# A change to a kernel

A Trainium2 kernel in raw Bass. Each change is traced through the code before it is run; then its result is given, and at the end why.

## The inputs

From the reference program:

~~~python
kernel_name = 'mk_cond_resid_d4_seqx_r4_8ca259'
~~~

The reference program's inputs, by name, type and shape:

~~~text
x: float32 [64, 64, 512]
itok_B_0_3: int32 [64]
itok_B_0_6: int32 [64]
itok_B_0_7: int32 [64]
itok_B_1_198: int32 [64]
L0_cond_W_base: float32 [512, 512]
L0_cond_Wt: float32 [512, 512]
L0_cond_A: float32 [4, 16, 512]
L0_cond_B_w: float32 [4, 512, 16]
L0_cond_Wp: float32 [512, 512]
L0_cond_scaling: float32 [4]
L1_cond_W: float32 [512, 512]
L1_cond_A: float32 [8, 16, 512]
L1_cond_Bm: float32 [8, 512, 16]
L1_cond_scalings: float32 [8]
L2_cond_weights: float32 [8, 64, 64]
L3_cond_weights: float32 [200, 64, 64]
~~~

## The kernel

This version passes the check below. Parts that the changes do not touch are left out, as marked.

~~~python
from contextlib import ExitStack
import concourse.bass as bass
from concourse import mybir
ALU = mybir.AluOpType
ACT = mybir.ActivationFunctionType
F32 = mybir.dt.float32
F32R = mybir.dt.float32r
I32 = mybir.dt.int32
PART = 128
BATCH = 64
SEQ = 64
D = 512
RANK = 16
E0 = 4
E1 = 8
E2 = 8
E3 = 200
KC = D // PART
PAIRS = BATCH * SEQ // PART
QUAD = 4
QUADS = PAIRS // QUAD
R0 = E0 * RANK
R1 = E1 * RANK
T0_ROWS = E1 * R0
ZR = 4 * RANK
def p_slot(i):
    return QUAD * (i & 1)
def wait(eng, sem, value):
    if not isinstance(value, int) or value > 0:
        eng.wait_ge(sem, value)
# ... lines 31 to 38 stand in the diff
        ident = sb("ident", [PART, PART])
        ident2 = sb("ident2", [PART, SEQ])
        owner = sb("owner", [PART, E1])
        ids = sb("ids", [PART, 4, BATCH], I32)
        code_part = sb("code_part", [1, 3, BATCH], I32)
        ef_code = sb("ef_code", [1, PAIRS], I32)
        g_code = sb("g_code", [1, QUADS], I32)
# ... lines 46 to 55 stand in the diff
        b1_sb = sb("b1_sb", [PART, E1, KC, RANK])
# ... lines 57 to 93 stand in the diff
        p_ps = ctx.enter_context(nc.psum_tensor("p_ps", [PART, D], F32))
        bank = [y_ps[0][:, 0:D], y_ps[0][:, D:], y_ps[1][:, 0:D], y_ps[1][:, D:],
                o_ps[0][:, :], o_ps[1][:, :], z_ps[:, :], p_ps[:, :]]
# ... lines 97 to 109 stand in the diff
        setup_act = sem("setup_act")
        setup_dve = sem("setup_dve")
        table_out = sem("table_out")
        iota_set, code_step, code_set, rows_set = sem("iota_set"), sem("code_step"), sem("code_set"), sem("rows_set")
        w2_placed = sem("w2_placed")
        p_done, ph_set, pl_set = sem("p_done"), sem("ph_set"), sem("pl_set")
        x_in = [sem(f"x_in{h}") for h in range(2)]
        xh_set, xl_set = sem("xh_set"), sem("xl_set")
        y_done, yh_set, yl_set = sem("y_done"), sem("yh_set"), sem("yl_set")
        rest_set = sem("rest_set")
        u_placed = sem("u_placed")
        z_done, zh_set, zl_set = sem("z_done"), sem("zh_set"), sem("zl_set")
        v_in = [sem(f"v_in{u}") for u in range(QUAD)]
        o_done, o_set = sem("o_done"), sem("o_set")
        o_out = [sem(f"o_out{h}") for h in range(2)]
# ... lines 125 to 151 stand in the diff
                             x_rows[:, bass.ds(QUAD * i + 2 * h, 2), :]).then_inc(x_in[h], 16)
            def store(i, h):
                sp.wait_ge(o_set, QUAD * i + 2 * h + 2)
                sp.dma_start(out_rows[:, bass.ds(QUAD * i + 2 * h, 2), :],
                             o_sb[:, 2 * h:2 * h + 2, :]).then_inc(o_out[h], 16)
            for h in range(2):
                load(0, h)
            sp.wait_ge(code_set, 1)
            def fetch_v(i, u):
                wait(sp, o_done, QUAD * (i - 1) + u + 1)
                code = sp.value_load(ef_code[0:1, bass.ds(QUAD * i + u, 1)], min_val=0, max_val=(E0 * E1) ** 2 - 1)
                for b in range(2):
                    ef = (code >> (5 * b)) & (E0 * E1 - 1)
                    f = (code >> (5 * b + 2)) & (E1 - 1)
                    for part, row in ((0, ef * RANK), (1, f * RANK + T0_ROWS)):
                        to = 32 * b + 16 * part
                        sp.dma_start(v_sel[u][to:to + RANK, :, :].rearrange("p h d -> p (h d)").bitcast(F32),
                                     v_table[bass.ds(row, RANK), :]).then_inc(v_in[u], 16)
            sp.wait_ge(setup_dve, DVE_DONE["v1_low"])
            sp.dma_start(v_table[T0_ROWS:, :],
                         v1_parts[:, :, :].rearrange("p h d -> p (h d)").bitcast(F32)).then_inc(table_out, 16)
            for n in range(E1 // 2):
                sp.wait_ge(setup_dve, DVE_DONE[f"t0_{n}_low"])
# ... lines 175 to 181 stand in the diff
                for h in range(2):
                    if not last:
                        load(i + 1, h)
# ... lines 185 to 189 left out
            with sp.Fori(1, QUADS - 1) as i:
                turn(i)
            turn(QUADS - 1, last=True)
            for h in range(2):
                sp.wait_ge(o_out[h], 16 * QUADS)
        @block.gpsimd
        def _(pool):
            nc.gpsimd.iota(lane[:, :], pattern=[[0, PAIRS]], base=0, channel_multiplier=1).then_inc(iota_set, 1)
            nc.gpsimd.memset(ident[:, :], 0.0).then_inc(ones_set, 1)
            nc.gpsimd.memset(owner[:, :], 1.0).then_inc(ones_set, 1)
            pool.wait_ge(ones_set, 2)
            nc.gpsimd.affine_select(out=ident[:, :], in_=ident[:, :], compare_op=ALU.not_equal, fill=1.0,
                                    base=0, pattern=[[-1, PART]], channel_multiplier=1).then_inc(ident_set, 1)
            nc.gpsimd.affine_select(out=owner[:, :], in_=owner[:, :], compare_op=ALU.is_ge, fill=0.0,
                                    base=0, pattern=[[-RANK, E1]], channel_multiplier=1).then_inc(ones_set, 1)
            pool.wait_ge(ones_set, 3)
            nc.gpsimd.affine_select(out=owner[:, :], in_=owner[:, :], compare_op=ALU.is_ge, fill=0.0,
                                    base=RANK - 1, pattern=[[RANK, E1]], channel_multiplier=-1).then_inc(ident_set, 1)
            for t in w2_diag:
# ... lines 209 to 222 stand in the diff
                    for part, e in ((0, (code >> (5 * b)) & (E0 - 1)), (1, ((code >> (5 * b + 2)) & (E1 - 1)) + E0)):
                        col = 32 * b + 16 * part
                        nc.gpsimd.tensor_copy(
# ... lines 226 to 231 stand in the diff
                place_u(0, u)
            def turn(i, last=False):
                for u in range(QUAD):
                    if not (last and u >= 2):
                        pool.wait_ge(z_done, QUAD * i + u + 1)
                        place_u(i + (u + 2) // QUAD, (u + 2) % QUAD)
            turn(0)
            with pool.Fori(1, QUADS - 1) as i:
                turn(i)
# ... lines 241 to 252 stand in the diff
            def read(name, dst, src):
# ... lines 254 to 277 stand in the diff
                wait(act, y_done, QUAD * i + u - 1)
                nc.scalar.activation(xh[u % 2][:, :], x_raw[:, u, :], ACT.Copy).then_inc(xh_set, 1)
            def high_y(i, u):
# ... lines 281 to 283 left out
                nc.scalar.activation(yh[u % 2][:, :, :],
                                     y_ps[u % 2][:, :].rearrange("p (k h t) -> p h k t", k=KC, h=2)[:, 0],
                                     ACT.Copy).then_inc(yh_set, 1)
            def high_p(i):
                act.wait_ge(p_done, i + 1)
                wait(act, y_done, QUAD * (i - 1))
                for b in range(2):
                    rows = slice(SEQ * b, SEQ * b + SEQ)
                    nc.scalar.activation(p_mix[rows, bass.ds(p_slot(i), QUAD), 0, rows],
                                         p_ps[rows, 0:QUAD * SEQ].rearrange("p (n d) -> p n d", d=SEQ),
                                         ACT.Copy).then_inc(ph_set, 1)
            def copy_out(i, u):
                act.wait_ge(o_done, QUAD * i + u + 1)
                wait(act, o_out[u // 2], 16 * i)
                nc.scalar.activation(o_sb[:, u, :], o_ps[u % 2][:, :], ACT.Copy).then_inc(o_set, 1)
            def step(i, u, last):
# ... lines 300 to 304 left out
                for b in range(2):
                    rows, toks = slice(ZR // 2 * b, ZR // 2 * b + ZR // 2), slice(SEQ * b, SEQ * b + SEQ)
                    nc.scalar.activation(zh[u % 2][rows, toks], z_ps[rows, toks], ACT.Copy).then_inc(zh_set, 1)
                if not (last and u >= QUAD - 2):
                    split_x(i, u + 2)
# ... lines 310 to 319 stand in the diff
            with act.Fori(1, QUADS - 1) as i:
                for u in range(QUAD):
                    step(i, u, False)
# ... lines 323 to 325 left out
        def _(dve):
            def link(ins):
                steps[0] += 1
# ... lines 329 to 334 stand in the diff
                half = slice(SEQ * b, SEQ * b + SEQ)
                link(nc.vector.tensor_scalar(lane64[half, :], lane[half, :], float(-SEQ * b), None, ALU.add))
                last = nc.vector.scalar_tensor_tensor(
                    out=w3_rows[half, :], in0=ids[half, 3, :].rearrange("p (j b) -> p b j", b=2)[:, b],
                    scalar=float(SEQ), in1=lane64[half, :], op0=ALU.mult, op1=ALU.add)
# ... lines 340 to 342 left out
            link(nc.vector.scalar_tensor_tensor(out=code_part[:, 0, :], in0=ids[0:1, 1, :], scalar=float(E0),
                                                in1=ids[0:1, 0, :], op0=ALU.mult, op1=ALU.add))
            ef = code_part[:, 0, :].rearrange("p (j b) -> p b j", b=2)
            link(nc.vector.scalar_tensor_tensor(out=ef_code[:, :], in0=ef[:, 1], scalar=float(E0 * E1),
                                                in1=ef[:, 0], op0=ALU.mult, op1=ALU.add))
            src, n, step_of = ids[0:1, 2, :], BATCH // 2, float(E2)
            for to in (code_part[:, 1, 0:BATCH // 2], code_part[:, 2, 0:BATCH // 4], g_code[:, :]):
                two = src.rearrange("p (j b) -> p b j", b=2)
                last = nc.vector.scalar_tensor_tensor(out=to, in0=two[:, 1], scalar=step_of, in1=two[:, 0],
                                                      op0=ALU.mult, op1=ALU.add)
                src, step_of = to, step_of * step_of
                if to.shape[1] > QUADS:
# ... lines 355 to 418 stand in the diff
                wait(dve, y_done, QUAD * i + u - 1)
                nc.vector.tensor_tensor(xl[u % 2][:, :], x_raw[:, u, :], xh[u % 2][:, :].bitcast(F32),
                                        ALU.subtract).then_inc(xl_set, 1)
            def low_y(i, u):
# ... lines 423 to 426 left out
                rest = y_rest[u % 2][:, :].rearrange("p (k t) -> p k t", k=KC)
                nc.vector.tensor_tensor(rest, y[:, 0], yh[u % 2][:, :, :].bitcast(F32),
                                        ALU.subtract).then_inc(rest_set, 1)
                dve.wait_ge(rest_set, QUAD * i + u + 1)
                nc.vector.tensor_tensor(yl[u % 2][:, :, :], y[:, 1], rest, ALU.add).then_inc(yl_set, 1)
            def low_p(i):
                dve.wait_ge(ph_set, 2 * (i + 1))
                wait(dve, y_done, QUAD * (i - 1))
                for b in range(2):
                    rows = slice(SEQ * b, SEQ * b + SEQ)
                    now = p_mix[rows, bass.ds(p_slot(i), QUAD), :, rows].rearrange("p n h d -> p h n d")
                    nc.vector.tensor_tensor(now[:, 1],
                                            p_ps[rows, 0:QUAD * SEQ].rearrange("p (n d) -> p n d", d=SEQ),
# ... lines 440 to 446 stand in the diff
            def place_w2(i):
                wait(dve, p_done, i)
                code = dve.value_load(g_code[0:1, bass.ds(i, 1)], min_val=0, max_val=E2 ** (2 * QUAD) - 1)
                for u in range(QUAD):
                    for b in range(2):
                        g = (code >> (3 * (2 * u + b))) & (E2 - 1)
                        rows = slice(SEQ * b, SEQ * b + SEQ)
                        nc.vector.tensor_copy(w2_diag[u][rows, rows],
                                              w2T[rows, bass.ds(g, 1), :].rearrange("p a c -> p (a c)")
                                              ).then_inc(w2_placed, 1)
            def step(i, u, last):
# ... lines 458 to 464 left out
                for b in range(2):
                    rows, toks = slice(ZR // 2 * b, ZR // 2 * b + ZR // 2), slice(SEQ * b, SEQ * b + SEQ)
                    nc.vector.tensor_tensor(zl[u % 2][rows, toks], z_ps[rows, toks],
                                            zh[u % 2][rows, toks].bitcast(F32), ALU.subtract).then_inc(zl_set, 1)
                if not (last and u >= QUAD - 2):
                    split_x(i, u + 2)
                if u == 1 and not last:
# ... lines 472 to 482 stand in the diff
            with dve.Fori(1, QUADS - 1) as i:
                for u in range(QUAD):
                    step(i, u, False)
            for u in range(QUAD):
                step(QUADS - 1, u, True)
# ... lines 488 to 504 stand in the diff
                                               w1_sb[:, o, PART * k:PART * k + PART], ident[:, :])
                last.then_inc(setup_ps, 1)
            pe.wait_ge(wp_in, 16)
            for s in range(KC):
                for o in range(KC):
                    last = nc.tensor.transpose(bank_of(f"wpT_{s}")[:, PART * o:PART * o + PART],
                                               wp_sb[:, o, s::KC], ident[:, :])
                last.then_inc(setup_ps, 1)
            pe.wait_ge(a1_in, 16)
            free_bank("a1T")
            for k in range(KC):
# ... lines 516 to 584 stand in the diff
                wait(pe, pl_set, 2 * i)
                for u in range(QUAD):
                    last = mm(p_ps[:, SEQ * u:SEQ * u + SEQ], w2_diag[u][:, :],
                              w3_all[:, bass.ds(QUAD * i + u, 1), :].rearrange("p a d -> p (a d)"), True, True)
                last.then_inc(p_done, 1)
            def mix(i, u):
                i, u = i + u // QUAD, u % QUAD
                pe.wait_ge(xl_set, QUAD * i + u + 1)
                wait(pe, yl_set, QUAD * i + u - 1)
                if u == 0:
                    pe.wait_ge(pl_set, 2 * (i + 1))
                both = p_mix[:, bass.ds(p_slot(i) + u, 1), :, :].rearrange("p a h d -> p (a h d)")
                for k in range(KC):
                    at = 2 * PART * k
                    cols = slice(PART * k, PART * k + PART)
                    mm(y_ps[u % 2][:, at:at + 2 * PART], xh[u % 2][:, cols], both, True, False)
                    last = mm(y_ps[u % 2][:, at:at + PART], xl[u % 2][:, cols],
                              p_mix[:, bass.ds(p_slot(i) + u, 1), 0, :].rearrange("p a d -> p (a d)"), False, True)
                last.then_inc(y_done, 1)
            def step(i, u, last):
                if u == 1 and not last:
                    token_mix(i + 1)
                if not (last and u == QUAD - 1):
                    mix(i, u + 1)
# ... lines 609 to 612 left out
                z = z_ps[0:ZR, 0:PART]
                for k in range(KC):
                    mm(z, u_sel[n][:, 0, k, :], yh[n][:, k, :], k == 0, False)
                    mm(z, u_sel[n][:, 0, k, :], yl[n][:, k, :], False, False)
                    done = mm(z, u_sel[n][:, 1, k, :], yh[n][:, k, :], False, k == KC - 1)
# ... lines 618 to 634 stand in the diff
                for u in range(QUAD):
                    step(i, u, False)
# ... lines 637 to 656 left out
~~~

## The check

Each version is built for the chip and then run in the instruction-level simulator with its race detector on. The run must end, and the outputs must be finite and agree with the reference within bounds. A version can fail by a data race, a semaphore race, a deadlock, NaN or inf, wrong values, a read of memory that it has not written, or a refusal by the build. The simulator fills memory that was never written with NaN and refuses most reads of bytes that still belong to an earlier tile.

## Change 1, to the kernel above

~~~diff
--- before.py
+++ after.py
@@ -31,8 +31,8 @@
 def build(nc, x, e0_ids, e1_ids, e2_ids, e3_ids, w_base, w_t, a0, b0, w_p, s0, w1, a1, b1, s1, w2, w3, out):
     ctx = ExitStack()
     with ctx:
-        def sb(name, shape, dt=F32):
-            return ctx.enter_context(nc.sbuf_tensor(name, shape, dt))
+        def sb(name, shape, dt=F32, of=ctx):
+            return of.enter_context(nc.sbuf_tensor(name, shape, dt))
         def sem(name):
             return ctx.enter_context(nc.semaphore(name))
         v_table = nc.dram_tensor("v_table", [T0_ROWS + R1, 2 * D], F32, kind="Internal").ap()
@@ -46,10 +46,33 @@
         lane = sb("lane", [PART, PAIRS], I32)
         lane64 = sb("lane64", [PART, PAIRS], I32)
         w3_rows = sb("w3_rows", [PART, PAIRS], I32)
-        wb_sb = sb("wb_sb", [PART, KC, D])
-        wt_sb = sb("wt_sb", [PART, KC, D])
-        wp_sb = sb("wp_sb", [PART, KC, D])
-        w1_sb = sb("w1_sb", [PART, KC, D])
+        first = ExitStack()
+        w1_sb = sb("w1_sb", [PART, KC, D], of=first)
+        wp_sb = sb("wp_sb", [PART, KC, D], of=first)
+        first.close()
+        t0_parts = sb("t0_parts", [PART, E1 // 2, 2, D], F32R, of=first)
+        first.close()
+        o_sb = sb("o_sb", [PART, QUAD, D])
+        yh = [sb(f"yh{n}", [PART, KC, PART], F32R) for n in range(2)]
+        yl = [sb(f"yl{n}", [PART, KC, PART], F32R) for n in range(2)]
+        second = ExitStack()
+        wb_sb = sb("wb_sb", [PART, KC, D], of=second)
+        wt_sb = sb("wt_sb", [PART, KC, D], of=second)
+        second.close()
+        xh = [sb(f"xh{n}", [PART, D], F32R) for n in range(2)]
+        xl = [sb(f"xl{n}", [PART, D], F32R) for n in range(2)]
+        y_rest = [sb(f"y_rest{n}", [PART, D]) for n in range(2)]
+        u_sel = [sb(f"u_sel{n}", [PART, 2, KC, ZR], F32R) for n in range(2)]
+        third = ExitStack()
+        wpT = sb("wpT", [PART, 2, KC, D], F32R, of=third)
+        third.close()
+        g01 = sb("g01", [PART, 2, KC, D], F32R)
+        fourth = ExitStack()
+        wt = sb("wt", [PART, 2, KC, D], F32R, of=fourth)
+        fourth.close()
+        v_sel = [sb(f"v_sel{u}", [PART, 2, D], F32R) for u in range(QUAD)]
+        wb = sb("wb", [PART, 2, KC, D], F32R)
+        g1 = sb("g1", [PART, 2, KC, D], F32R)
         a0_sb = sb("a0_sb", [R0, D])
         a1_sb = sb("a1_sb", [PART, D])
         b0_sb = sb("b0_sb", [PART, E0, KC, RANK])
@@ -57,37 +80,29 @@
         s0_sb = sb("s0_sb", [PART, E0])
         s1_sb = sb("s1_sb", [PART, E1])
         w2_sb = sb("w2_sb", [PART, E2 // 2, SEQ])
-        b0_by = sb("b0_by", [PART, KC, E0, RANK])
+        b0_by = sb("b0_by", [PART, 2, KC, E0, RANK], F32R)
+        b0_now = sb("b0_now", [PART, KC, E0, RANK])
         b1_by = sb("b1_by", [PART, KC, E1, RANK])
-        g1 = sb("g1", [PART, KC, D])
-        wpT = sb("wpT", [PART, KC, D])
-        a0T = sb("a0T", [PART, KC, R0])
-        a1T = sb("a1T", [PART, KC, R1])
-        v0T = sb("v0T", [PART, KC, 2, R0])
+        a0T = sb("a0T", [PART, 2, KC, R0], F32R)
+        a1T = sb("a1T", [PART, 2, KC, R1], F32R)
+        v0 = sb("v0", [R0, D])
+        v0T = sb("v0T", [PART, 2, KC, 2, R0], F32R)
+        u0T = sb("u0T", [R0, D])
+        gu1T = sb("gu1T", [PART, D])
         v1 = sb("v1", [PART, D])
         v1_parts = sb("v1_parts", [PART, 2, D], F32R)
-        cross = sb("cross", [PART, E1, R0])
+        cross_all = sb("cross_all", [PART, E1, R0])
+        cross = sb("cross", [PART, 2, E1, R0], F32R)
         v0g1 = sb("v0g1", [PART, D])
         t0_sum = sb("t0_sum", [PART, 2, D])
-        t0_parts = sb("t0_parts", [PART, E1 // 2, 2, D], F32R)
-        gh = sb("gh", [PART, KC, D], F32R)
-        gl = sb("gl", [PART, KC, D], F32R)
         u_tab = sb("u_tab", [PART, 2, KC, E0 + E1, RANK], F32R)
         w2T = sb("w2T", [PART, E2, SEQ])
         w3_all = sb("w3_all", [PART, PAIRS, SEQ])
         p_mix = sb("p_mix", [PART, 2 * QUAD, 2, PART], F32R)
         w2_diag = [sb(f"w2_diag{u}", [PART, PART]) for u in range(QUAD)]
         x_raw = sb("x_raw", [PART, QUAD, D])
-        xh = [sb(f"xh{n}", [PART, D], F32R) for n in range(2)]
-        xl = [sb(f"xl{n}", [PART, D], F32R) for n in range(2)]
-        yh = [sb(f"yh{n}", [PART, KC, PART], F32R) for n in range(2)]
-        yl = [sb(f"yl{n}", [PART, KC, PART], F32R) for n in range(2)]
-        y_rest = [sb(f"y_rest{n}", [PART, D]) for n in range(2)]
-        u_sel = [sb(f"u_sel{n}", [PART, 2, KC, ZR], F32R) for n in range(2)]
         zh = [sb(f"zh{n}", [PART, PART], F32R) for n in range(2)]
         zl = [sb(f"zl{n}", [PART, PART], F32R) for n in range(2)]
-        v_sel = [sb(f"v_sel{u}", [PART, 2, D], F32R) for u in range(QUAD)]
-        o_sb = sb("o_sb", [PART, QUAD, D])
         y_ps = [ctx.enter_context(nc.psum_tensor(f"y_ps{n}", [PART, 2 * D], F32)) for n in range(2)]
         o_ps = [ctx.enter_context(nc.psum_tensor(f"o_ps{n}", [PART, D], F32)) for n in range(2)]
         z_ps = ctx.enter_context(nc.psum_tensor("z_ps", [PART, D], F32))
@@ -97,13 +112,13 @@
         ones_set = sem("ones_set")
         ident_set = sem("ident_set")
         ident2_set = sem("ident2_set")
-        zero_set = sem("zero_set")
+        zero_set, v_zero = sem("zero_set"), sem("v_zero")
         ids_in = sem("ids_in")
         a1_in, w1_in, wb_in = sem("a1_in"), sem("w1_in"), sem("wb_in")
         a0_in, wt_in, wp_in = sem("a0_in"), sem("wt_in"), sem("wp_in")
         b0_in, b1_in, w2_in = sem("b0_in"), sem("b1_in"), sem("w2_in")
-        w3_in = sem("w3_in")
-        wb_plus = sem("wb_plus")
+        w3_in = [sem(f"w3_in{n}") for n in range(2)]
+        w1_plus, wb_plus = sem("w1_plus"), sem("wb_plus")
         b_scaled = sem("b_scaled")
         w3_plus = sem("w3_plus")
         setup_ps = sem("setup_ps")
@@ -125,27 +140,30 @@
         x_rows = x.rearrange("(n b) s d -> n (b s) d", b=2).rearrange("n p d -> p n d")
         out_rows = out.rearrange("(n b) s d -> n (b s) d", b=2).rearrange("n p d -> p n d")
         w3_flat = w3.rearrange("e c d -> (e c) d")
-        ORDER = ["g1_0", "g1_1", "g1_2", "g1_3", "wpT_0", "wpT_1", "wpT_2", "wpT_3",
-                 "a1T", "v1", "v0T", "cross", "v0g1", "t0_0", "t0_1", "t0_2", "t0_3",
-                 "w2T", "a0T", "u0", "gu1", "g01_0", "g01_1", "g01_2", "g01_3"]
-        ACT_STEPS = ["g1_0", "g1_1", "g1_2", "g1_3", "wpT_0", "wpT_1", "wpT_2", "wpT_3",
-                     "a1T", "v1", "v1_high", "v0g1", "t0_0_high", "t0_1_high", "t0_2_high", "t0_3_high",
-                     "u0", "gu1", "g01_0", "g01_1", "g01_2", "g01_3"]
-        DVE_STEPS = ["g1_0", "g1_1", "g1_2", "g1_3", "v1_low", "v0T", "cross",
+        ORDER = {"g1_0": 0, "g1_1": 1, "g1_2": 2, "g1_3": 3, "wpT_0": 4, "wpT_1": 5, "wpT_2": 6, "wpT_3": 7,
+                 "a1T": 0, "a0T": 1, "w2T": 2, "v1": 3, "v0": 4, "gu1T": 5, "v0T": 6, "u0T": 7,
+                 "v0g1": 0, "cross": 1, "gu1": 2, "u0": 3, "t0_0": 4, "t0_1": 5, "t0_2": 6, "t0_3": 7,
+                 "g01_0": 4, "g01_1": 5, "g01_2": 6, "g01_3": 2}
+        ACT_STEPS = ["g1_0", "g1_1", "g1_2", "g1_3", "wb_high", "wpT_0", "wpT_1", "wpT_2", "wpT_3",
+                     "a1T", "a0T", "b0_high", "v1", "v1_high", "wt_high", "v0", "gu1T", "v0T", "u0T",
+                     "v0g1", "cross_high", "gu1", "u0", "t0_0_high", "t0_1_high", "t0_2_high", "t0_3_high",
+                     "g01_0", "g01_1", "g01_2", "g01_3"]
+        DVE_STEPS = ["b0_low", "g1_0", "g1_1", "g1_2", "g1_3", "wb_low", "wpT_0", "wpT_1", "wpT_2", "wpT_3",
+                     "a1T", "a0T", "w2T_0", "w2T", "v1_low", "wt_low", "v0T", "cross", "cross_low", "gu1", "u0",
                      "t0_0", "t0_1", "t0_0_low", "t0_2", "t0_1_low", "t0_3", "t0_2_low", "t0_3_low",
-                     "w2T_0", "w2T", "a0T", "u0", "gu1", "g01_0", "g01_1", "g01_2", "g01_3"]
+                     "g01_0", "g01_1", "g01_2", "g01_3"]
         ACT_DONE = {name: n + 1 for n, name in enumerate(ACT_STEPS)}
         DVE_DONE = {name: n + 1 for n, name in enumerate(DVE_STEPS)}
         place = {name: n for n, name in enumerate(ORDER)}
         def bank_of(name):
-            return bank[place[name] % 8]
+            return bank[ORDER[name]]
         block = ctx.enter_context(nc.Block())
         @block.sync
         def _(sp):
             sp.dma_start(w1_sb[:, :, :], w1.rearrange("(c p) d -> p c d", p=PART)).then_inc(w1_in, 16)
             sp.dma_start(wp_sb[:, :, :], w_p.rearrange("(c p) d -> p c d", p=PART)).then_inc(wp_in, 16)
+            sp.dma_start(wb_sb[:, :, :], w_base.rearrange("(c p) d -> p c d", p=PART)).then_inc(wb_in, 16)
             sp.dma_start(wt_sb[:, :, :], w_t.rearrange("(c p) d -> p c d", p=PART)).then_inc(wt_in, 16)
-            sp.dma_start(wb_sb[:, :, :], w_base.rearrange("(c p) d -> p c d", p=PART)).then_inc(wb_in, 16)
             def load(i, h):
                 wait(sp, xl_set, QUAD * (i - 1) + 2 * h + 2)
                 sp.dma_start(x_raw[:, 2 * h:2 * h + 2, :],
@@ -175,7 +193,7 @@
                 sp.dma_start(v_table[PART * n:PART * n + PART, :],
                              t0_parts[:, n, :, :].rearrange("p h d -> p (h d)").bitcast(F32)).then_inc(table_out, 16)
             sp.wait_ge(table_out, 16 * (1 + E1 // 2))
-            sp.wait_ge(zero_set, 13)
+            sp.wait_ge(v_zero, QUAD)
             for u in range(QUAD):
                 fetch_v(0, u)
             def turn(i, last=False):
@@ -209,14 +227,12 @@
                 nc.gpsimd.memset(t[:, :], 0.0).then_inc(zero_set, 1)
             for t in zh + zl:
                 nc.gpsimd.memset(t[:, :].bitcast(F32), 0.0).then_inc(zero_set, 1)
-            for t in v_sel:
-                nc.gpsimd.memset(t[:, :, :].bitcast(F32), 0.0).then_inc(zero_set, 1)
             nc.gpsimd.memset(p_mix[:, :, :, :].bitcast(F32), 0.0).then_inc(zero_set, 1)
             pool.wait_ge(rows_set, 1)
             for j in range(PAIRS):
                 pool.indirect_dma_start(
                     out=w3_all[:, j, :], out_offset=None, in_=w3_flat,
-                    in_offset=bass.IndirectOffsetOnAxis(ap=w3_rows[:, j:j + 1], axis=0)).then_inc(w3_in, 16)
+                    in_offset=bass.IndirectOffsetOnAxis(ap=w3_rows[:, j:j + 1], axis=0)).then_inc(w3_in[min(j // QUAD, 1)], 16)
             def place_u(i, u):
                 code = pool.value_load(ef_code[0:1, bass.ds(QUAD * i + u, 1)], min_val=0, max_val=(E0 * E1) ** 2 - 1)
                 for b in range(2):
@@ -226,6 +242,9 @@
                             u_sel[u % 2][:, :, :, col:col + RANK],
                             u_tab[:, :, :, bass.ds(e, 1), :].rearrange("p h k a r -> p h k (a r)")
                         ).then_inc(u_placed, 1)
+            pool.wait_ge(setup_ps, place["u0T"] + 1)
+            for t in v_sel:
+                nc.gpsimd.memset(t[:, :, :].bitcast(F32), 0.0).then_inc(v_zero, 1)
             pool.wait_ge(code_set, 1)
             pool.wait_ge(setup_dve, DVE_DONE["gu1"])
             for u in range(2):
@@ -241,12 +260,12 @@
             turn(QUADS - 1, last=True)
         @block.scalar
         def _(act):
-            for n, t in enumerate((e0_ids, e1_ids, e2_ids, e3_ids)):
-                act.dma_start(ids[:, n, :], t.partition_broadcast(PART)).then_inc(ids_in, 16)
             act.dma_start(b0_sb[:, :, :, :], b0.rearrange("e (p s) r -> p e s r", s=KC)).then_inc(b0_in, 16)
             act.dma_start(s0_sb[:, :], s0.partition_broadcast(PART)).then_inc(b0_in, 16)
             act.dma_start(b1_sb[:, :, :, :], b1.rearrange("e (p s) r -> p e s r", s=KC)).then_inc(b1_in, 16)
             act.dma_start(s1_sb[:, :], s1.partition_broadcast(PART)).then_inc(b1_in, 16)
+            for n, t in enumerate((e0_ids, e1_ids, e2_ids, e3_ids)):
+                act.dma_start(ids[:, n, :], t.partition_broadcast(PART)).then_inc(ids_in, 16)
             act.dma_start(a1_sb[:, :], a1.rearrange("f r d -> (f r) d")).then_inc(a1_in, 16)
             act.dma_start(a0_sb[:, :], a0.rearrange("e r d -> (e r) d")).then_inc(a0_in, 16)
             act.dma_start(w2_sb[:, :, :], w2.rearrange("(n g) c d -> (g c) n d", g=2)).then_inc(w2_in, 16)
@@ -254,24 +273,36 @@
                 act.wait_ge(setup_ps, place[name] + 1)
                 nc.scalar.activation(dst, src, ACT.Copy).then_inc(setup_act, 1)
             for k in range(KC):
-                read(f"g1_{k}", g1[:, k, :], bank_of(f"g1_{k}"))
-            for k in range(KC):
-                read(f"wpT_{k}", wpT[:, k, :], bank_of(f"wpT_{k}"))
-            read("a1T", a1T[:, :, :].rearrange("p k r -> p (k r)"), bank_of("a1T"))
+                read(f"g1_{k}", g1[:, 0, k, :], bank_of(f"g1_{k}"))
+            act.wait_ge(wb_plus, KC)
+            nc.scalar.activation(wb[:, 0, :, :], wb_sb[:, :, :], ACT.Copy).then_inc(setup_act, 1)
+            for k in range(KC):
+                read(f"wpT_{k}", wpT[:, 0, k, :], bank_of(f"wpT_{k}"))
+            read("a1T", a1T[:, 0, :, :].rearrange("p k r -> p (k r)"), bank_of("a1T"))
+            read("a0T", a0T[:, 0, :, :].rearrange("p k r -> p (k r)"), bank_of("a0T")[:, 0:KC * R0])
+            act.wait_ge(b_scaled, 1)
+            nc.scalar.activation(b0_by[:, 0, :, :, :], b0_now[:, :, :, :], ACT.Copy).then_inc(setup_act, 1)
             read("v1", v1[:, :].rearrange("p (n s) -> p s n", s=KC),
                  bank_of("v1").rearrange("p (s n) -> p s n", s=KC))
             act.wait_ge(setup_act, ACT_DONE["v1"])
             nc.scalar.activation(v1_parts[:, 0, :], v1[:, :], ACT.Copy).then_inc(setup_act, 1)
+            act.wait_ge(wt_in, 16)
+            nc.scalar.activation(wt[:, 0, :, :], wt_sb[:, :, :], ACT.Copy).then_inc(setup_act, 1)
+            read("v0", v0[:, :], bank_of("v0")[0:R0, :])
+            read("gu1T", gu1T[:, :], bank_of("gu1T"))
+            read("v0T", v0T[:, 0, :, :, :], bank_of("v0T")[:, 0:KC * R0].rearrange("p (k r) -> p k r", k=KC)
+                 .unsqueeze(2).to_broadcast([PART, KC, 2, R0]))
+            read("u0T", u0T[:, :], bank_of("u0T")[0:R0, :])
             read("v0g1", v0g1[:, :], bank_of("v0g1"))
+            act.wait_ge(setup_dve, DVE_DONE["cross"])
+            nc.scalar.activation(cross[:, 0, :, :], cross_all[:, :, :], ACT.Copy).then_inc(setup_act, 1)
+            read("gu1", u_tab[:, 0, :, E0:, :].rearrange("p k e r -> p k (e r)"),
+                 bank_of("gu1").rearrange("p (k r) -> p k r", k=KC))
+            read("u0", u_tab[:, 0, :, 0:E0, :].rearrange("p k e r -> p k (e r)"),
+                 bank_of("u0")[:, 0:KC * R0].rearrange("p (k r) -> p k r", k=KC))
             for n in range(E1 // 2):
                 act.wait_ge(setup_dve, DVE_DONE[f"t0_{n}"])
                 nc.scalar.activation(t0_parts[:, n, 0, :], t0_sum[:, n % 2, :], ACT.Copy).then_inc(setup_act, 1)
-            read("u0", u_tab[:, 0, :, 0:E0, :].rearrange("p k e r -> p k (e r)"),
-                 bank_of("u0")[:, 0:KC * R0].rearrange("p (k r) -> p k r", k=KC))
-            read("gu1", u_tab[:, 0, :, E0:, :].rearrange("p k e r -> p k (e r)"),
-                 bank_of("gu1").rearrange("p (k r) -> p k r", k=KC))
-            for k in range(KC):
-                read(f"g01_{k}", gh[:, k, :], bank_of(f"g01_{k}"))
             def split_x(i, u):
                 i, u = i + u // QUAD, u % QUAD
                 act.wait_ge(x_in[u // 2], 16 * (i + 1))
@@ -310,10 +341,14 @@
                 if u == 1 and not last:
                     high_p(i + 1)
                 copy_out(i, u)
-            act.wait_ge(zero_set, 13)
+            act.wait_ge(zero_set, 9)
+            act.wait_ge(setup_dve, DVE_DONE["wt_low"])
             high_p(0)
             split_x(0, 0)
             split_x(0, 1)
+            for k in range(KC):
+                read(f"g01_{k}", g01[:, 0, k, :], bank_of(f"g01_{k}"))
+            act.wait_ge(table_out, 16 * (1 + E1 // 2))
             high_y(0, 0)
             for u in range(QUAD):
                 step(0, u, False)
@@ -329,6 +364,11 @@
                 ins.then_inc(code_step, 1)
                 dve.wait_ge(code_step, steps[0])
             steps = [0]
+            dve.wait_ge(ident_set, 1)
+            dve.wait_ge(w1_in, 16)
+            for k in range(KC):
+                blk = w1_sb[:, k, PART * k:PART * k + PART]
+                nc.vector.tensor_tensor(blk, blk, ident[:, :], ALU.add).then_inc(w1_plus, 1)
             dve.wait_ge(ids_in, 64)
             dve.wait_ge(iota_set, 1)
             for b in range(2):
@@ -355,64 +395,63 @@
                     link(last)
             last.then_inc(code_set, 1)
             dve.wait_ge(ident_set, 2)
-            for b in range(2):
-                half = slice(SEQ * b, SEQ * b + SEQ)
-                nc.vector.tensor_copy(ident2[half, :], ident[half, half]).then_inc(ident2_set, 1)
-            def read(name, dst, src, in1, op):
-                dve.wait_ge(setup_ps, place[name] + 1)
-                nc.vector.tensor_tensor(dst, src, in1, op).then_inc(setup_dve, 1)
-            for k in range(KC):
-                dve.wait_ge(setup_act, ACT_DONE[f"g1_{k}"])
-                blk = slice(PART * k, PART * k + PART)
-                read(f"g1_{k}", g1[:, k, blk], bank_of(f"g1_{k}")[:, blk], ident[:, :], ALU.add)
-            for (b_in, b_sb, b_by, s_sb, n) in ((b0_in, b0_sb, b0_by, s0_sb, E0), (b1_in, b1_sb, b1_by, s1_sb, E1)):
+            for (b_in, b_sb, b_by, s_sb, n) in ((b0_in, b0_sb, b0_now, s0_sb, E0), (b1_in, b1_sb, b1_by, s1_sb, E1)):
                 dve.wait_ge(b_in, 32)
                 nc.vector.tensor_tensor(b_by[:, :, :, :].rearrange("p s e r -> p e s r"), b_sb[:, :, :, :],
                                         s_sb[:, :].unsqueeze(2).unsqueeze(3).to_broadcast([PART, n, KC, RANK]),
                                         ALU.mult).then_inc(b_scaled, 1)
-            dve.wait_ge(setup_act, ACT_DONE["v1_high"])
-            nc.vector.tensor_tensor(v1_parts[:, 1, :], v1[:, :], v1_parts[:, 0, :].bitcast(F32),
-                                    ALU.subtract).then_inc(setup_dve, 1)
-            dve.wait_ge(setup_ps, place["v0T"] + 1)
-            nc.vector.tensor_copy(v0T[:, :, :, :],
-                                  bank_of("v0T")[:, 0:KC * R0].rearrange("p (k r) -> p k r", k=KC).unsqueeze(2)
-                                  .to_broadcast([PART, KC, 2, R0])).then_inc(setup_dve, 1)
-            read("cross", cross[:, :, :], bank_of("cross")[:, 0:R0].unsqueeze(1).to_broadcast([PART, E1, R0]),
-                 owner[:, :].unsqueeze(2).to_broadcast([PART, E1, R0]), ALU.mult)
+            def read(name, dst, src, in1, op):
+                dve.wait_ge(setup_ps, place[name] + 1)
+                nc.vector.tensor_tensor(dst, src, in1, op).then_inc(setup_dve, 1)
+            def low(dst, src, high, ready):
+                dve.wait_ge(setup_act, ACT_DONE[ready])
+                nc.vector.tensor_tensor(dst, src, high.bitcast(F32), ALU.subtract).then_inc(setup_dve, 1)
+            def read_low(name, dst, src, high):
+                dve.wait_ge(setup_act, ACT_DONE[name])
+                read(name, dst, src, high.bitcast(F32), ALU.subtract)
+            for b in range(2):
+                half = slice(SEQ * b, SEQ * b + SEQ)
+                nc.vector.tensor_copy(ident2[half, :], ident[half, half]).then_inc(ident2_set, 1)
+            low(b0_by[:, 1, :, :, :], b0_now[:, :, :, :], b0_by[:, 0, :, :, :], "b0_high")
+            for k in range(KC):
+                read_low(f"g1_{k}", g1[:, 1, k, :], bank_of(f"g1_{k}"), g1[:, 0, k, :])
             dve.wait_ge(wb_in, 16)
             for k in range(KC):
                 blk = wb_sb[:, k, PART * k:PART * k + PART]
                 nc.vector.tensor_tensor(blk, blk, ident[:, :], ALU.add).then_inc(wb_plus, 1)
+            low(wb[:, 1, :, :], wb_sb[:, :, :], wb[:, 0, :, :], "wb_high")
+            for k in range(KC):
+                read_low(f"wpT_{k}", wpT[:, 1, k, :], bank_of(f"wpT_{k}"), wpT[:, 0, k, :])
+            read_low("a1T", a1T[:, 1, :, :].rearrange("p k r -> p (k r)"), bank_of("a1T"),
+                     a1T[:, 0, :, :].rearrange("p k r -> p (k r)"))
+            read_low("a0T", a0T[:, 1, :, :].rearrange("p k r -> p (k r)"), bank_of("a0T")[:, 0:KC * R0],
+                     a0T[:, 0, :, :].rearrange("p k r -> p (k r)"))
+            w2_bank = bank_of("w2T")[0:SEQ, :].rearrange("p (g c) -> p g c", c=SEQ)
+            eye = ident[0:SEQ, 0:SEQ].unsqueeze(1).to_broadcast([SEQ, E2, SEQ])
+            for b in range(2):
+                read("w2T", w2T[SEQ * b:SEQ * b + SEQ, :, :], w2_bank, eye, ALU.add)
+            low(v1_parts[:, 1, :], v1[:, :], v1_parts[:, 0, :], "v1_high")
+            low(wt[:, 1, :, :], wt_sb[:, :, :], wt[:, 0, :, :], "wt_high")
+            read_low("v0T", v0T[:, 1, :, :, :], bank_of("v0T")[:, 0:KC * R0].rearrange("p (k r) -> p k r", k=KC)
+                     .unsqueeze(2).to_broadcast([PART, KC, 2, R0]), v0T[:, 0, :, :, :])
+            read("cross", cross_all[:, :, :], bank_of("cross")[:, 0:R0].unsqueeze(1).to_broadcast([PART, E1, R0]),
+                 owner[:, :].unsqueeze(2).to_broadcast([PART, E1, R0]), ALU.mult)
+            low(cross[:, 1, :, :], cross_all[:, :, :], cross[:, 0, :, :], "cross_high")
+            read_low("gu1", u_tab[:, 1, :, E0:, :].rearrange("p k e r -> p k (e r)"),
+                     bank_of("gu1").rearrange("p (k r) -> p k r", k=KC),
+                     u_tab[:, 0, :, E0:, :].rearrange("p k e r -> p k (e r)"))
+            read_low("u0", u_tab[:, 1, :, 0:E0, :].rearrange("p k e r -> p k (e r)"),
+                     bank_of("u0")[:, 0:KC * R0].rearrange("p (k r) -> p k r", k=KC),
+                     u_tab[:, 0, :, 0:E0, :].rearrange("p k e r -> p k (e r)"))
             dve.wait_ge(setup_act, ACT_DONE["v0g1"])
-            def t0_low(n):
-                dve.wait_ge(setup_act, ACT_DONE[f"t0_{n}_high"])
-                nc.vector.tensor_tensor(t0_parts[:, n, 1, :], t0_sum[:, n % 2, :],
-                                        t0_parts[:, n, 0, :].bitcast(F32), ALU.subtract).then_inc(setup_dve, 1)
             for n in range(E1 // 2):
                 if n >= 2:
                     dve.wait_ge(setup_dve, DVE_DONE[f"t0_{n - 2}_low"])
                 read(f"t0_{n}", t0_sum[:, n % 2, :], bank_of(f"t0_{n}"), v0g1[:, :], ALU.add)
                 if n > 0:
-                    t0_low(n - 1)
-            t0_low(E1 // 2 - 1)
-            w2_bank = bank_of("w2T")[0:SEQ, :].rearrange("p (g c) -> p g c", c=SEQ)
-            eye = ident[0:SEQ, 0:SEQ].unsqueeze(1).to_broadcast([SEQ, E2, SEQ])
-            for b in range(2):
-                read("w2T", w2T[SEQ * b:SEQ * b + SEQ, :, :], w2_bank, eye, ALU.add)
-            dve.wait_ge(setup_ps, place["a0T"] + 1)
-            nc.vector.tensor_copy(a0T[:, :, :].rearrange("p k r -> p (k r)"),
-                                  bank_of("a0T")[:, 0:KC * R0]).then_inc(setup_dve, 1)
-            dve.wait_ge(setup_act, ACT_DONE["u0"])
-            read("u0", u_tab[:, 1, :, 0:E0, :].rearrange("p k e r -> p k (e r)"),
-                 bank_of("u0")[:, 0:KC * R0].rearrange("p (k r) -> p k r", k=KC),
-                 u_tab[:, 0, :, 0:E0, :].rearrange("p k e r -> p k (e r)").bitcast(F32), ALU.subtract)
-            dve.wait_ge(setup_act, ACT_DONE["gu1"])
-            read("gu1", u_tab[:, 1, :, E0:, :].rearrange("p k e r -> p k (e r)"),
-                 bank_of("gu1").rearrange("p (k r) -> p k r", k=KC),
-                 u_tab[:, 0, :, E0:, :].rearrange("p k e r -> p k (e r)").bitcast(F32), ALU.subtract)
-            for k in range(KC):
-                dve.wait_ge(setup_act, ACT_DONE[f"g01_{k}"])
-                read(f"g01_{k}", gl[:, k, :], bank_of(f"g01_{k}"), gh[:, k, :].bitcast(F32), ALU.subtract)
+                    low(t0_parts[:, n - 1, 1, :], t0_sum[:, (n - 1) % 2, :], t0_parts[:, n - 1, 0, :],
+                        f"t0_{n - 1}_high")
+            low(t0_parts[:, n, 1, :], t0_sum[:, n % 2, :], t0_parts[:, n, 0, :], f"t0_{n}_high")
             def split_x(i, u):
                 i, u = i + u // QUAD, u % QUAD
                 dve.wait_ge(xh_set, QUAD * i + u + 1)
@@ -440,7 +479,9 @@
                                             now[:, 0].bitcast(F32), ALU.subtract).then_inc(pl_set, 1)
             def add_w3(i):
                 if isinstance(i, int) and i == 0:
-                    dve.wait_ge(w3_in, 16 * PAIRS)
+                    dve.wait_ge(w3_in[0], 16 * QUAD)
+                else:
+                    dve.wait_ge(w3_in[1], 16 * (PAIRS - QUAD))
                 w = w3_all[:, bass.ds(QUAD * i, QUAD), :]
                 nc.vector.tensor_tensor(w, w, ident2[:, :].unsqueeze(1).to_broadcast([PART, QUAD, SEQ]),
                                         ALU.add).then_inc(w3_plus, 1)
@@ -472,11 +513,13 @@
                     low_p(i + 1)
             dve.wait_ge(ident2_set, 2)
             add_w3(0)
-            dve.wait_ge(zero_set, 13)
+            dve.wait_ge(zero_set, 9)
             place_w2(0)
             low_p(0)
             split_x(0, 0)
             split_x(0, 1)
+            for k in range(KC):
+                read_low(f"g01_{k}", g01[:, 1, k, :], bank_of(f"g01_{k}"), g01[:, 0, k, :])
             low_y(0, 0)
             for u in range(QUAD):
                 step(0, u, False)
@@ -488,17 +531,22 @@
         @block.tensor
         def _(pe):
             def free_bank(name):
-                n = place[name] - 8
-                if n >= 0:
-                    before = ORDER[n]
-                    if before in ACT_DONE:
-                        pe.wait_ge(setup_act, ACT_DONE[before])
-                    if before in DVE_DONE:
-                        pe.wait_ge(setup_dve, DVE_DONE[before])
+                for before in list(ORDER)[:place[name]]:
+                    if ORDER[before] == ORDER[name]:
+                        last = before
+                if last in ACT_DONE:
+                    pe.wait_ge(setup_act, ACT_DONE[last])
+                if last in DVE_DONE:
+                    pe.wait_ge(setup_dve, DVE_DONE[last])
             def mm(dst, lhsT, rhs, start, stop):
                 return nc.tensor.matmul(dst, lhsT, rhs, start=start, stop=stop)
+            def product(dst, lhsT, rhs, chunks=KC):
+                for k in range(chunks):
+                    for a, b in ((0, 0), (0, 1), (1, 0)):
+                        last = mm(dst, lhsT(a, k), rhs(b, k), k == 0 and a == b == 0, k == chunks - 1 and a == 1)
+                return last
             pe.wait_ge(ident_set, 1)
-            pe.wait_ge(w1_in, 16)
+            pe.wait_ge(w1_plus, KC)
             for k in range(KC):
                 for o in range(KC):
                     last = nc.tensor.transpose(bank_of(f"g1_{k}")[:, PART * o:PART * o + PART],
@@ -516,69 +564,65 @@
                 last = nc.tensor.transpose(bank_of("a1T")[:, PART * k:PART * k + PART],
                                            a1_sb[:, PART * k:PART * k + PART], ident[:, :])
             last.then_inc(setup_ps, 1)
+            pe.wait_ge(a0_in, 16)
+            free_bank("a0T")
+            for k in range(KC):
+                last = nc.tensor.transpose(bank_of("a0T")[:, R0 * k:R0 * k + R0],
+                                           a0_sb[:, PART * k:PART * k + PART], ident[0:R0, 0:R0])
+            last.then_inc(setup_ps, 1)
+            pe.wait_ge(w2_in, 16)
+            free_bank("w2T")
+            for n in range(E2 // 2):
+                last = nc.tensor.transpose(bank_of("w2T")[0:SEQ, PART * n:PART * n + PART],
+                                           w2_sb[:, n, :], ident[:, :])
+            last.then_inc(setup_ps, 1)
             free_bank("v1")
             pe.wait_ge(b_scaled, 2)
             for s in range(KC):
                 last = nc.tensor.transpose(bank_of("v1")[:, PART * s:PART * s + PART],
                                            b1_by[:, s, :, :].rearrange("p e r -> p (e r)"), ident[:, :])
             last.then_inc(setup_ps, 1)
+            free_bank("v0")
+            pe.wait_ge(setup_dve, DVE_DONE["wpT_3"])
+            product(bank_of("v0")[0:R0, :], lambda a, s: b0_by[:, a, s, :, :].rearrange("p e r -> p (e r)"),
+                    lambda b, s: wpT[:, b, s, :]).then_inc(setup_ps, 1)
+            free_bank("gu1T")
+            pe.wait_ge(setup_dve, DVE_DONE["a1T"])
+            product(bank_of("gu1T"), lambda a, k: a1T[:, a, k, :], lambda b, k: wb[:, b, k, :]).then_inc(setup_ps, 1)
             free_bank("v0T")
-            pe.wait_ge(setup_act, ACT_DONE["wpT_3"])
-            for t in range(KC):
-                for s in range(KC):
-                    last = mm(bank_of("v0T")[:, R0 * t:R0 * t + R0], wpT[:, s, PART * t:PART * t + PART],
-                              b0_by[:, s, :, :].rearrange("p e r -> p (e r)"), s == 0, s == KC - 1)
+            pe.wait_ge(setup_act, ACT_DONE["v0"])
+            for k in range(KC):
+                last = nc.tensor.transpose(bank_of("v0T")[:, R0 * k:R0 * k + R0],
+                                           v0[:, PART * k:PART * k + PART], ident[0:R0, 0:R0])
             last.then_inc(setup_ps, 1)
+            free_bank("u0T")
+            pe.wait_ge(setup_dve, DVE_DONE["wt_low"])
+            product(bank_of("u0T")[0:R0, :], lambda a, k: a0T[:, a, k, :],
+                    lambda b, k: wt[:, b, k, :]).then_inc(setup_ps, 1)
+            free_bank("v0g1")
             pe.wait_ge(setup_dve, DVE_DONE["v0T"])
-            pe.wait_ge(setup_act, ACT_DONE["a1T"])
+            product(bank_of("v0g1"), lambda a, k: v0T[:, a, k, :, :].rearrange("p t r -> p (t r)"),
+                    lambda b, k: g1[:, b, k, :]).then_inc(setup_ps, 1)
             free_bank("cross")
-            for k in range(KC):
-                last = mm(bank_of("cross")[:, 0:R0], a1T[:, k, :], v0T[:, k, 0, :], k == 0, k == KC - 1)
+            product(bank_of("cross")[:, 0:R0], lambda a, k: a1T[:, a, k, :],
+                    lambda b, k: v0T[:, b, k, 0, :]).then_inc(setup_ps, 1)
+            free_bank("gu1")
+            pe.wait_ge(setup_act, ACT_DONE["gu1T"])
+            for k in range(KC):
+                last = nc.tensor.transpose(bank_of("gu1")[:, PART * k:PART * k + PART],
+                                           gu1T[:, PART * k:PART * k + PART], ident[:, :])
             last.then_inc(setup_ps, 1)
-            free_bank("v0g1")
-            for k in range(KC):
-                last = mm(bank_of("v0g1")[:, :], v0T[:, k, :, :].rearrange("p t r -> p (t r)"), g1[:, k, :],
-                          k == 0, k == KC - 1)
+            free_bank("u0")
+            pe.wait_ge(setup_act, ACT_DONE["u0T"])
+            for k in range(KC):
+                last = nc.tensor.transpose(bank_of("u0")[:, R0 * k:R0 * k + R0],
+                                           u0T[:, PART * k:PART * k + PART], ident[0:R0, 0:R0])
             last.then_inc(setup_ps, 1)
-            pe.wait_ge(setup_dve, DVE_DONE["cross"])
-            pe.wait_ge(setup_act, ACT_DONE["v1"])
+            pe.wait_ge(setup_dve, DVE_DONE["cross_low"])
             for n in range(E1 // 2):
                 free_bank(f"t0_{n}")
-                mm(bank_of(f"t0_{n}")[:, :], cross[:, 2 * n:2 * n + 2, :].rearrange("p f r -> p (f r)"), v1[:, :],
-                   True, True).then_inc(setup_ps, 1)
-            pe.wait_ge(w2_in, 16)
-            free_bank("w2T")
-            for n in range(E2 // 2):
-                last = nc.tensor.transpose(bank_of("w2T")[0:SEQ, PART * n:PART * n + PART],
-                                           w2_sb[:, n, :], ident[:, :])
-            last.then_inc(setup_ps, 1)
-            pe.wait_ge(a0_in, 16)
-            free_bank("a0T")
-            for k in range(KC):
-                last = nc.tensor.transpose(bank_of("a0T")[:, R0 * k:R0 * k + R0],
-                                           a0_sb[:, PART * k:PART * k + PART], ident[0:R0, 0:R0])
-            last.then_inc(setup_ps, 1)
-            pe.wait_ge(wt_in, 16)
-            pe.wait_ge(setup_dve, DVE_DONE["a0T"])
-            free_bank("u0")
-            for t in range(KC):
-                for k in range(KC):
-                    last = mm(bank_of("u0")[:, R0 * t:R0 * t + R0], wt_sb[:, k, PART * t:PART * t + PART],
-                              a0T[:, k, :], k == 0, k == KC - 1)
-            last.then_inc(setup_ps, 1)
-            pe.wait_ge(wb_plus, KC)
-            free_bank("gu1")
-            for t in range(KC):
-                for k in range(KC):
-                    last = mm(bank_of("gu1")[:, PART * t:PART * t + PART], wb_sb[:, k, PART * t:PART * t + PART],
-                              a1T[:, k, :], k == 0, k == KC - 1)
-            last.then_inc(setup_ps, 1)
-            for t in range(KC):
-                free_bank(f"g01_{t}")
-                for k in range(KC):
-                    last = mm(bank_of(f"g01_{t}")[:, :], wb_sb[:, k, PART * t:PART * t + PART], g1[:, k, :],
-                              k == 0, k == KC - 1)
-                last.then_inc(setup_ps, 1)
+                product(bank_of(f"t0_{n}"), lambda a, k: cross[:, a, 2 * n:2 * n + 2, :].rearrange("p f r -> p (f r)"),
+                        lambda b, k: v1_parts[:, b, :], chunks=1).then_inc(setup_ps, 1)
             def token_mix(i):
                 pe.wait_ge(w2_placed, 2 * QUAD * (i + 1))
                 pe.wait_ge(w3_plus, i + 1)
@@ -618,17 +662,22 @@
                 done.then_inc(z_done, 1)
                 wait(pe, o_set, QUAD * i + u - 1)
                 for k in range(KC):
-                    mm(o_ps[n][:, :], yh[n][:, k, :], gh[:, k, :], k == 0, False)
-                    mm(o_ps[n][:, :], yh[n][:, k, :], gl[:, k, :], False, False)
-                    mm(o_ps[n][:, :], yl[n][:, k, :], gh[:, k, :], False, False)
+                    mm(o_ps[n][:, :], yh[n][:, k, :], g01[:, 0, k, :], k == 0, False)
+                    mm(o_ps[n][:, :], yh[n][:, k, :], g01[:, 1, k, :], False, False)
+                    mm(o_ps[n][:, :], yl[n][:, k, :], g01[:, 0, k, :], False, False)
                 pe.wait_ge(zl_set, 2 * (QUAD * i + u + 1))
                 pe.wait_ge(v_in[u], 64 * (i + 1))
                 mm(o_ps[n][:, :], zh[n][:, :], v_sel[u][:, 0, :], False, False)
                 mm(o_ps[n][:, :], zh[n][:, :], v_sel[u][:, 1, :], False, False)
                 mm(o_ps[n][:, :], zl[n][:, :], v_sel[u][:, 0, :], False, True).then_inc(o_done, 1)
+            pe.wait_ge(setup_dve, DVE_DONE["t0_3"])
+            token_mix(0)
+            for t in range(KC):
+                free_bank(f"g01_{t}")
+                product(bank_of(f"g01_{t}"), lambda a, k: wb[:, a, k, PART * t:PART * t + PART],
+                        lambda b, k: g1[:, b, k, :]).then_inc(setup_ps, 1)
+            mix(0, 0)
             pe.wait_ge(setup_dve, DVE_DONE["g01_3"])
-            token_mix(0)
-            mix(0, 0)
             for u in range(QUAD):
                 step(0, u, False)
             with pe.Fori(1, QUADS - 1) as i:
~~~

### Trace

1. The hunks, in order.
- `sb` gains `of`. SBUF layout: w1_sb/wp_sb, then t0_parts, then o_sb/yh/yl share one span; wb_sb/wt_sb with xh/xl/y_rest/u_sel; wpT with g01; wt with v_sel. wb and g1 stand alone.
- New split tensors (b0_by, a0T, a1T, v0T, cross) and b0_now, v0, u0T, gu1T, cross_all. Semaphores v_zero, w1_plus and a split w3_in.
- ORDER becomes a name-to-bank dict; ACT_STEPS and DVE_STEPS are reordered. The wb and wt loads swap.
- SP waits on v_zero. Pool moves the v_sel memsets after `setup_ps` u0T, just before `place_u`.
- ACT and DVE set-up is rewritten; zero_set 13 becomes 9; the g01 reads move after split_x.
- PE: `free_bank`, `product`, the new set-up order, gh/gl become g01, and token_mix(0) comes before g01.

2. Space. Each shared span is 16 KiB: w1_sb + wp_sb = 8 + 8; t0_parts = 4·2·512·4 = 16; o_sb 8 + yh 4 + yl 4 = 16; xh 4 + xl 4 + y_rest 4 + u_sel 4 = 16. Six such spans (wb and g1 included) give 98304 bytes. The rest comes to about 86 KiB, the largest being w3_all, p_mix and x_raw at 8192 each and u_tab at 6144. About 182 KiB against the 208 KiB usable that the Trainium skill's SBUF page states. It fits.

3. Does t0_parts overwrite w1_sb or wp_sb while PE still reads them? ACT's t0_0 high waits for `DVE_DONE["t0_0"]`, and that DVE read waits for setup_ps of t0_0. The TensorE page states that matmuls start and complete in program order, so the wpT transposes are finished. The DMA that fills w1_sb precedes w1_plus. Closed.

4. Does yh/yl/o_sb overwrite t0_parts before it is stored? ACT has `act.wait_ge(table_out, 16 * (1 + E1 // 2))`, 80 in all, the sum of five DMAs, before `high_y(0, 0)`. The yl write adds `rest`, whose write subtracts `yh[u % 2]`; its waits at 423-426 are left out, but the printed data flow needs yh first.

5. xh over wb_sb: ACT waits for `DVE_DONE["wt_low"]`, step 16, which follows wb_low, step 6. xl waits for xh_set. v_sel over wt: Pool waits for setup_ps u0T + 1, and u0T is the last reader of wt; wt_low precedes u0T by PE's wait. SP then waits for v_zero = QUAD. u_sel over wt_sb: Pool's later wait on step 20 covers step 16. g01 over wpT: wpT's reader is v0, far earlier on PE. All ordered.

6. Numbering. ORDER's insertion sequence is g1, wpT, a1T, a0T, w2T, v1, v0, gu1T, v0T, u0T, v0g1, cross, gu1, u0, t0, g01. PE emits the same sequence, one setup_ps increment each. Banks: v0g1 (0) waits for a1T; cross (1) for a0T; gu1 (2) for w2T, DVE only; u0 (3) for v1, ACT only; t0_0 (4) for v0; t0_3 (7) for u0T; g01_0..2 for t0_0..2; g01_3 (2) for gu1. token_mix(0) writes bank 7 after `DVE_DONE["t0_3"]`. mix(0,0) uses banks 0 and 1, whose readers finish before t0_3. Banks 2 to 6 are used after `DVE_DONE["g01_3"]`. No collision here.

7. DVE step numbers by hand: b0_low 1, g1 2–5, wb_low 6, wpT 7–10, a1T 11, a0T 12, w2T_0 13, w2T 14, v1_low 15, wt_low 16, v0T 17, cross 18, cross_low 19, gu1 20, u0 21, t0_0 22. The emitted DVE code follows this: `read_low("gu1", ...)` and then `read_low("u0", ...)`. Formerly u0 stood before gu1, so gu1 done implied u0 done.

8. Who waits for u_tab? Pool: `pool.wait_ge(setup_dve, DVE_DONE["gu1"])`, unchanged in text, then `place_u(0, u)` for u = 0, 1. The wait is now for 20. `place_u` reads `u_tab[:, :, :, bass.ds(e, 1), :]` with e = `(code >> (5 * b)) & (E0 - 1)`, in 0..3, for part 0, and f + 4, in 4..11, for part 1. Does value 20 cover e in 0..3? Rows 4 to 11 are gu1's: `u_tab[:, 0, :, E0:, :]` on ACT and `u_tab[:, 1, :, E0:, :]` on DVE, both complete at 20. Rows 0 to 3 are u0's: ACT writes `u_tab[:, 0, :, 0:E0, :]` after its gu1 step, and DVE writes `u_tab[:, 1, :, 0:E0, :]`, raising setup_dve to 21.

9. Could another Pool wait order them? Its earlier ones in printed lines are ones_set, rows_set, `setup_ps` at u0T + 1, which precedes the u0 transposes, and code_set, from the id arithmetic long before. `place_u`, printed whole, contains only a value_load of ef_code and copies. The v_sel memsets add time but no ordering. The loop's `pool.wait_ge(z_done, ...)` guards only place_u(0,2) onward. So Pool's part-0 copies for pairs 0 and 1 are unordered with both the ACT write and the DVE write of u0. Whatever e is, the read falls in rows 0..3, so overlap is certain. If Pool is early, those bytes are unwritten.

10. Remaining places. zero_set: w2_diag 4 + zh/zl 4 + p_mix 1 = 9, matching. w3_in[0] totals 4·16 and w3_in[1] 28·16, matching the waits. `b_scaled` ≥ 1 on ACT is met by b0 first, in DVE order. `product` with chunks=1 starts at (0,0) and stops at a = 1. Deadlock: ACT's cross_high needs DVE cross, which needs PE cross; t0 highs need DVE t0, which needs v0g1 from ACT earlier; high_p(0) needs token_mix(0), which needs DVE's place_w2 and add_w3, both before DVE's low_p. PE's g01 products need t0 and gu1 finished and stand behind token_mix(0). No cycle appears.

11. Ranking. One fault stands: Pool reads u_tab rows 0..3 after setup_dve = 20 while their writers finish at 21. No wait orders the pair on any schedule, so the race detector should report it; a read of unwritten NaN is a possible form of the same fault. The forecast is a data race on u_tab between GpSimd's `place_u` and the u0 writes.

Verdict before the run: it fails with a data race (chance of passing: 4 in 100).

### Result

The version deadlocked.

~~~text
DeadlockException: Deadlock detected!
simulate(): machine quiescent with 30 timeline(s) still parked — deadlock:
  core 0 I-1676: parked on SemWait { wait: SyncWait { sync_type: semaphore, id: 118, ant_name: Some("wb_plus"), wait_mode: sem_ge_imm, wait_value: Some(4), wait_reg: None }, receive_overhead_ns: 8 }
  core 0 I-1973: parked on SemWait { wait: SyncWait { sync_type: semaphore, id: 122, ant_name: Some("setup_act"), wait_mode: sem_ge_imm, wait_value: Some(12), wait_reg: None }, receive_overhead_ns: 7 }
[cut]
~~~

## Trying a fix

The message, cut after two of 30 waits, shows `wb_plus` at 4 and `setup_act` at 12. Printed code places the first on ACT: `act.wait_ge(wb_plus, KC)`, before `wb_high`, step 5. The second is DVE's: `low(b0_by...)` waits for `b0_high`, step 12 (g1 1-4, wb_high 5, wpT 6-9, a1T 10, a0T 11). DVE raises `wb_plus` only after that low and the g1 lows, so each waits for the other. The change's new `b0_high` position closed this cycle. `b0_high` must precede the `wb_plus` wait; delaying `b0_low` instead would lose PE's cover for v0 at `wpT_3`. The same kind of slip, an order that its waiter does not match, stands at Pool: gu1 is setup_dve 20, u0 is 21, so it must wait for u0, as step 8 recounts.

~~~diff
--- before.py
+++ after.py
@@ -145,6 +145,6 @@
                  "v0g1": 0, "cross": 1, "gu1": 2, "u0": 3, "t0_0": 4, "t0_1": 5, "t0_2": 6, "t0_3": 7,
                  "g01_0": 4, "g01_1": 5, "g01_2": 6, "g01_3": 2}
-        ACT_STEPS = ["g1_0", "g1_1", "g1_2", "g1_3", "wb_high", "wpT_0", "wpT_1", "wpT_2", "wpT_3",
-                     "a1T", "a0T", "b0_high", "v1", "v1_high", "wt_high", "v0", "gu1T", "v0T", "u0T",
+        ACT_STEPS = ["g1_0", "g1_1", "g1_2", "g1_3", "b0_high", "wb_high", "wpT_0", "wpT_1", "wpT_2", "wpT_3",
+                     "a1T", "a0T", "v1", "v1_high", "wt_high", "v0", "gu1T", "v0T", "u0T",
                      "v0g1", "cross_high", "gu1", "u0", "t0_0_high", "t0_1_high", "t0_2_high", "t0_3_high",
                      "g01_0", "g01_1", "g01_2", "g01_3"]
@@ -247,5 +247,5 @@
                 nc.gpsimd.memset(t[:, :, :].bitcast(F32), 0.0).then_inc(v_zero, 1)
             pool.wait_ge(code_set, 1)
-            pool.wait_ge(setup_dve, DVE_DONE["gu1"])
+            pool.wait_ge(setup_dve, DVE_DONE["u0"])
             for u in range(2):
                 place_u(0, u)
@@ -275,4 +275,6 @@
             for k in range(KC):
                 read(f"g1_{k}", g1[:, 0, k, :], bank_of(f"g1_{k}"))
+            act.wait_ge(b_scaled, 1)
+            nc.scalar.activation(b0_by[:, 0, :, :, :], b0_now[:, :, :, :], ACT.Copy).then_inc(setup_act, 1)
             act.wait_ge(wb_plus, KC)
             nc.scalar.activation(wb[:, 0, :, :], wb_sb[:, :, :], ACT.Copy).then_inc(setup_act, 1)
@@ -281,6 +283,4 @@
             read("a1T", a1T[:, 0, :, :].rearrange("p k r -> p (k r)"), bank_of("a1T"))
             read("a0T", a0T[:, 0, :, :].rearrange("p k r -> p (k r)"), bank_of("a0T")[:, 0:KC * R0])
-            act.wait_ge(b_scaled, 1)
-            nc.scalar.activation(b0_by[:, 0, :, :, :], b0_now[:, :, :, :], ACT.Copy).then_inc(setup_act, 1)
             read("v1", v1[:, :].rearrange("p (n s) -> p s n", s=KC),
                  bank_of("v1").rearrange("p (s n) -> p s n", s=KC))
~~~

`b0_high` becomes ACT step 5 and needs only `b_scaled`, which DVE raises before its first low. DVE can then pass `b0_low`, finish g1 and raise `wb_plus`. The list and the emitted order agree, and other step numbers follow by name. Pool's wait at 21 covers both halves of u0 and gu1. No space or count changes. The remaining risk is a hidden fault in the shared spans or in left-out lines; the printed waits appear to order them. Chance of passing: 84 in 100.

The patched version passed the check.

The run confirms that the cycle is gone; it did not go on a chip. The patch cures it and gives up no printed order: DVE raises `b_scaled` before `wb_plus` anyway. Two claims of the try are too strong: that `b0_high` must precede the `wb_plus` wait, and that delaying `b0_low` would lose PE's cover. Moving the `b0_low` step, in list and code, to directly after the `wb_plus` additions also breaks the cycle, and it stays before `wpT_3`. Pool's hunk was not tested alone.

## Why change 1 failed

The deciding rule comes from the code: each engine runs its own waits in program order. Before the change no printed ACT set-up step waited directly for DVE before t0_0, and `b0_by` had no low half. A chip would hang as well; the Trainium skill's page on debugging hangs names unsatisfiable semaphore waits as a cause.

The trace in hindsight. Step 10 went wrong: "No cycle appears". It followed cross_high, the t0 highs and high_p(0), but not the first set-up waits. It even noted that `b_scaled` meets the b0_high wait, without counting the eleven ACT steps ahead of b0_high. Step 7 listed b0_low first and checked emission order only.

Step 11 consequently counted one fault where there were two, and forecast the one that the run could not reach. The race of steps 8 and 9 follows from the code, and the patched version does not have it, since Pool now waits for `DVE_DONE["u0"]`. In the failing version Pool never gets there: PE's `free_bank("a1T")` needs DVE's g1_0, so `setup_ps` never reaches Pool's u0T wait. No run showed the race.

To carry over. When a change adds or reorders steps on engines that wait for each other, write their lists side by side, with every semaphore wait and increment and not only the step counts. For every wait, check that the awaited step and all steps before it can finish without anything later on the waiting engine, also by way of a third engine.
